# A change to a kernel

A Trainium2 kernel in raw Bass. Each change is traced through the code before it is run; then its result is given, and at the end why.

## The inputs

From the reference program:

~~~python
kernel_name = 'mk_macaron_d2_jaxref_r8_3252b5'
~~~

The reference program's inputs, by name, type and shape:

~~~text
L0_attn_x: float32 [16, 256, 128]
L0_attn_w_qkv: float32 [384, 128]
L0_attn_w_gated: float32 [128, 128]
L0_attn_w_proj: float32 [128, 128]
L0_attn_gn_weight: float32 [128]
L0_attn_gn_bias: float32 [128]
L0_ffn_rW1: float32 [128, 512]
L0_ffn_rb1: float32 [512]
L0_ffn_rW2: float32 [512, 512]
L0_ffn_rb2: float32 [512]
L0_ffn_rW3: float32 [512, 8]
L0_ffn_rb3: float32 [8]
L0_ffn_eW1: float32 [8, 128, 512]
L0_ffn_eb1: float32 [8, 512]
L0_ffn_eW2: float32 [8, 512, 128]
L0_ffn_eb2: float32 [8, 128]
L1_attn_w_qkv: float32 [384, 128]
L1_attn_w_proj: float32 [128, 128]
L1_attn_b_proj: float32 [128]
L1_ffn_wq: float32 [128, 128]
L1_ffn_wk: float32 [128, 128]
L1_ffn_wv: float32 [128, 128]
L1_ffn_wp: float32 [128, 128]
L1_ffn_wo: float32 [128, 128]
L1_ffn_ln1_g: float32 [128]
L1_ffn_ln1_b: float32 [128]
L1_ffn_ln2_g: float32 [128]
L1_ffn_ln2_b: float32 [128]
L1_ffn_sel_w: float32 [128, 32]
L1_ffn_keys: float32 [32, 128, 128]
L1_ffn_values: float32 [32, 128, 128]
~~~

## The kernel

This version passes the check below. Parts that the changes do not touch are left out, as marked.

~~~python
from contextlib import ExitStack
import numpy as np
import concourse.bass as bass
from concourse import mybir
F32 = mybir.dt.float32
F32R = mybir.dt.float32r
BF16 = mybir.dt.bfloat16
U32 = mybir.dt.uint32
ALU = mybir.AluOpType
ACT = mybir.ActivationFunctionType
AX = mybir.AxisListType
P = 128
B, T, C = 16, 256, 128
TT = T // P
H, HD = 16, 8
QUAD = 4
E0, HID, CAP = 8, 512, 40
KH = HID // P
E1, TOPK = 32, 4
# ... lines 20 to 25 stand in the diff
class Ring:
    def __init__(self, psum, filled, emptied, per, banks):
        self.psum, self.filled, self.emptied, self.per, self.banks = psum, filled, emptied, per, banks
    def nth(self, item, k):
        return item[0] * self.per + k + 1
    def bank(self, item, k):
        return self.psum[:, (item[1] * self.per + k) % self.banks, :]
    def done(self, item, k):
        return self.nth(item, k) + self.banks
class Pool_:
    def __init__(self, nc, ctx, tag):
        self.nc, self.ctx, self.tag, self.sems = nc, ctx, tag, []
        ctx.callback(self.clear)
    def clear(self):
        if self.sems:
            self.nc.clear_and_free_semaphores(self.sems)
            self.nc.all_engine_barrier()
    def sb(self, name, shape, dt=F32):
        return self.ctx.enter_context(self.nc.sbuf_tensor(f"{self.tag}_{name}", shape, dt))
    def ps(self, name, shape, dt=F32):
        return self.ctx.enter_context(self.nc.psum_tensor(f"{self.tag}_{name}", shape, dt))
    def sem(self, name):
        self.sems.append(self.nc.alloc_semaphore(f"{self.tag}_{name}"))
        return self.sems[-1]
def is_first(s, at=0):
# ... lines 51 to 53 left out
def before(item, n=1):
# ... lines 55 to 57 left out
def routed_ffn(nc, tag, x_sb, k, w):
    G, GT, NB = B // 2, 4, 4
    S = E0 * CAP
    SW, NW = 2 * CAP, E0 // 2
    XW = NB * CAP
    W = GT * P
    HR, KR = 4, 3
    x_g = x_sb[:, :, :].rearrange("p (g t) c -> p g t c", t=GT)
    with ExitStack() as ctx:
        a = Pool_(nc, ctx, tag)
        xn = a.sb("xn", [P, 2, GT, C])
        stats, mv = a.sb("stats", [P, GT, 6]), a.sb("mv", [P, GT, 2])
        veps, rstd = a.sb("veps", [P, GT]), a.sb("rstd", [P, GT])
        xt = a.sb("xt", [P, W])
# ... lines 72 to 79 left out
        mask = a.sb("mask", [P, GT, E0], BF16)
        off, pos = a.sb("off", [P, GT, E0]), a.sb("pos", [P, GT, E0])
        d = a.sb("d", [P, GT * E0, CAP])
        xd = a.sb("xd", [P, E0, NB, CAP])
# ... lines 84 to 90 stand in the diff
            group, q, e = s - 1, (s - 2) // 2, 4 * (s % 2)
            route, given, expert, closed = s < G, 0 <= group < G, 2 <= s < G + 2, s >= 4 and s % 2 == 0
            if s == 0:
                orders["ra"] += [("x", 0), ("h1", (0, 0)), ("h1", (0, 2))]
                orders["rv"] += [("h1", (0, 1)), ("h1", (0, 3))]
            if given:
                orders["rv"].append(("count", group))
# ... lines 98 to 135 left out
        block = ctx.enter_context(nc.Block())
# ... lines 137 to 139 left out
        def _(sp):
            if w.load is not None:
                w.load(sp)
                w.load_positions(sp)
# ... lines 144 to 711 left out
        self.psum, self.filled, self.emptied, self.banks = psum, filled, emptied, banks
        self.fills = fills
    def _place(self, it, name):
        s, par = it
# ... lines 716 to 720 left out
        at = present.index(name)
# ... lines 722 to 724 left out
    def bank(self, it, name):
        return self.psum[:, self._place(it, name)[1] % self.banks, :]
    def done(self, it, name):
        return self.nth(it, name) + self.banks
class Pipeline:
    LAST = B + 2
# ... lines 731 to 746 left out
def heads_of(v):
    def at(vm, par, t):
        whole = vm[:, par, t, :, :]
        return bass.AP(whole.tensor, whole.offset, [list(whole.ap[0]), [C + HD, QUAD], [QUAD * HD, H // QUAD], [1, HD]])
    return at(*v)
# ... lines 752 to 754 left out
USED = 6 * HD
BOUNCED, LANDED = 16 * 6, 16 * 2
def write_slots(sp, parts, scratch, bounced):
    slots = scratch.rearrange("u n c t -> u c n t")
    sp.dma_start(slots[0, :, 0:3, :], parts[:, 0, 0, :].unsqueeze(1).to_broadcast([P, 3, T])).then_inc(bounced, 16)
    sp.dma_start(slots[0, :, 3:5, :], parts[:, 1, 0, :].unsqueeze(1).to_broadcast([P, 2, T])).then_inc(bounced, 16)
    sp.dma_start(slots[0, :, 5:6, :], parts[:, 2:3, 0, :]).then_inc(bounced, 16)
    sp.dma_start(slots[1, :, 0:3, :], parts[:, 0:3, 1, :]).then_inc(bounced, 16)
    sp.dma_start(slots[1, :, 3:5, :], parts[:, 0:2, 1, :]).then_inc(bounced, 16)
    sp.dma_start(slots[1, :, 5:6, :], parts[:, 0:1, 1, :]).then_inc(bounced, 16)
class Bench:
    def __init__(self, psum, filled, emptied, order, banks=2):
        self.psum, self.filled, self.emptied, self.order, self.banks = psum, filled, emptied, order, banks
        self.place = {item: n for n, item in enumerate(order)}
        self.turn = {}
        for n, (name, i) in enumerate(order):
            self.turn[name, i] = 1 + sum(1 for other, _ in order[:n] if emptied[other] is emptied[name])
    def bank(self, name, i):
        return self.psum[:, self.place[name, i] % self.banks, :]
    def full(self, eng, name, i):
        eng.wait_ge(self.filled, self.place[name, i] + 1)
    def done(self, eng, name, i):
        eng.wait_ge(self.emptied[name], self.turn[name, i])
    def free(self, eng, name, i):
        if self.place[name, i] >= self.banks:
            self.done(eng, *self.order[self.place[name, i] - self.banks])
def stack_parts(sp, parts, scratch, qs, ks, parts_ready, bounced, stacked, passed, sr):
    def step(it, inner=False):
        i, par = it
# ... lines 784 to 799 left out
        for u, dst in enumerate((qs, ks)):
# ... lines 801 to 805 left out
def retention(nc, tag, x_sb, k, io):
    x_b = x_sb[:, :, :].rearrange("p (b t) c -> p b t c", t=TT)
    NS, DB, AR, SB, VB = 16, 3, 3, 5, 4
    LAST = B + 3
    with ExitStack() as ctx:
        a = Pool_(nc, ctx, tag)
        w0, wp = a.sb("w0", [P, 6, C]), a.sb("wp", [P, C])
        rope, causal, group = a.sb("rope", [P, 4, T]), a.sb("causal", [P, P]), a.sb("group", [P, P])
        gnw, gnb = a.sb("gnw", [P, 2]), a.sb("gnb", [P, 1])
        stats, mv = a.sb("stats", [P, TT, 6]), a.sb("mv", [P, TT, 2])
        veps, rstd = a.sb("veps", [P, TT]), a.sb("rstd", [P, TT])
        xn, xt = a.sb("xn", [P, TT, C]), a.sb("xt", [P, T])
        qp, kp = a.sb("qp", [P, 2, T]), a.sb("kp", [P, 2, T])
        qk, rest = a.sb("qk", [P, 2, T]), a.sb("rest", [P, 2, T])
        parts = a.sb("parts", [P, 2, 3, 2, T], BF16)
        qs, ks = k.qs, k.ks
        scratch = nc.dram_tensor(f"{tag}_scratch", (2, 2, 6, P, T), BF16, kind="Internal").ap()
        vm = a.sb("vm", [P, VB, TT, QUAD, C])
# ... lines 824 to 828 left out
        yn, gated = a.sb("yn", [P, T]), a.sb("gated", [P, T])
        ob = a.sb("ob", [P, TT, C])
        y_ps = a.ps("y", [P, 2, 512])
        sd, so = a.ps("sd", [P, DB, QUAD, P]), a.ps("so", [P, QUAD, P])
        order = []
# ... lines 834 to 836 left out
        desk_taken, desk_turned = a.sem("desk_taken"), a.sem("desk_turned")
        emptied = {name: desk_taken for name in ("xt", "o", "gm", "v", "gv", "g")}
        emptied.update(q=desk_turned, k=desk_turned)
        desk = Bench(a.ps("desk", [P, 2, 512]), a.sem("desk_filled"), emptied, order)
# ... lines 841 to 846 left out
        LOADS = 16 * 7
        block = ctx.enter_context(nc.Block())
        def batch(s, lag):
            return s - lag if 0 <= s - lag < B else None
        def at(s, n, slot):
            return batch(s, slot // NS) if n == slot % NS else None
        @block.sync
        def _(sp):
            for dst, src in ((w0[:, :, :], io["w0"].rearrange("p (n c) -> p n c", c=C)), (rope[:, :, :], io["rope"]),
                             (group[:, :], io["group"]), (gnw[:, 0:1], io["gnw"]), (causal[:, :], io["causal"]),
                             (gnb[:, :], io["gnb"]), (wp[:, :], io["w0p"])):
                sp.dma_start(dst, src).then_inc(loaded, 16)
            for i in range(B):
                par = i % 2
                sp.wait_ge(parts_ready, i + 1)
# ... lines 862 to 864 left out
                sp.wait_ge(bounced, (i + 1) * BOUNCED)
                if i:
                    sp.wait_ge(stacked, i * LANDED)
                for u, dst in enumerate((qs, ks)):
                    sp.dma_start(dst[0:USED, par, :, :].rearrange("s h t -> s (h t)"),
                                 scratch[par, u].rearrange("n (d h) t -> (n d) (h t)", h=H)).then_inc(stacked, 16)
            sp.wait_ge(stacked, B * LANDED)
        @block.tensor
        def _(pe):
            def scores(i, r, half):
                par, n = i % 2, (i * QUAD + r) * 2 + half
                if r == 0 and half == 0:
                    pe.wait_ge(stacked, (i + 1) * LANDED)
                if n >= DB:
                    pe.wait_ge(masked, n - DB + 1)
# ... lines 880 to 886 stand in the diff
                    return
                n = i * QUAD + r
                if n:
# ... lines 890 to 896 stand in the diff
                if r == 0:
                    desk.done(pe, "v", i)
                    if i >= 2:
                        pe.wait_ge(yn_ready, i - 1)
                pe.wait_ge(masked, 2 * n + 2)
                pe.wait_ge(copied, n + 1)
                for j in range(QUAD):
                    q = slice(j * QUAD * HD, (j + 1) * QUAD * HD)
# ... lines 905 to 910 left out
                mm.then_inc(av_done, 1)
            def project(s, n):
                i = at(s, n, 6)
                if i is not None:
                    pe.wait_ge(xn_ready, (i + 1) * TT)
# ... lines 916 to 987 left out
            def copy(dst, src):
                return nc.scalar.activation(dst, src, ACT.Copy)
# ... lines 990 to 1065 left out
            def measure(i):
                if i:
                    dve.wait_ge(xn_ready, i * TT)
                for t in range(TT):
                    nc.vector.bn_stats(stats[:, t, :], x_b[:, i, t, :]).then_inc(ln_stats, 1)
                dve.wait_ge(ln_stats, (i + 1) * TT)
                nc.vector.memset(k.idle, 0.0)
                for t in range(TT):
                    last = nc.vector.bn_aggr(mv[:, t, :], stats[:, t, :])
                last.then_inc(ln_aggr, 1)
# ... lines 1076 to 1207 left out
def positions_weights(nc, a, io, w):
    w.selw, w.ln = a.sb("selw", [P, E1]), a.sb("ln", [P, 4])
    w.ws = a.sb("ws", [ROWS, 2, H, C], BF16)
# ... lines 1211 to 1213 left out
    scratch = nc.dram_tensor("wp_scratch", (6, P, C), BF16, kind="Internal").ap()
    def load(sp):
# ... lines 1216 to 1222 left out
        for first, run in RUNS:
            for u in range(2):
                sp.dma_start(w.ws[first * HD:(first + run) * HD, u, :, :].rearrange("s h f -> s (h f)"),
                             slots_of(scratch[u], run, 2 * P * C, C)).then_inc(w.ws_stacked, 16)
        sp.wait_ge(w.small_loaded, w.small_count)
        sp.wait_ge(w.ws_stacked, STACKED)
    def split(dve):
        dve.wait_ge(w.wp_loaded, 16)
        nc.vector.tensor_copy(w.wp_parts[:, 0, :, :], w.wp[:, :, :]).then_inc(w.wp_split, 1)
        dve.wait_ge(w.wp_split, 1)
        nc.vector.tensor_tensor(w.wp_rest[:, :, :], w.wp[:, :, :], w.wp_parts[:, 0, :, :], ALU.subtract)\
            .then_inc(w.wp_split, 1)
        dve.wait_ge(w.wp_split, 2)
        nc.vector.tensor_copy(w.wp_parts[:, 1, :, :], w.wp_rest[:, :, :]).then_inc(w.wp_split, 1)
        dve.wait_ge(w.wp_split, 3)
        nc.vector.tensor_tensor(w.wp_parts[:, 2, :, :], w.wp_rest[:, :, :], w.wp_parts[:, 1, :, :], ALU.subtract)\
            .then_inc(w.wp_split, 1)
    w.load_positions, w.split_positions = load, split
def relative_ffn(nc, tag, x_sb, k, w, io):
    with ExitStack() as ctx:
        a = Pool_(nc, ctx, tag)
        x2t = a.sb("x2t", [P, B * TT, P])
        gates = a.sb("gates", [P, B * TT, E1])
# ... lines 1246 to 1252 stand in the diff
    SB = 2 if rel else 4
    NR, RRS, AHEAD, RAW = 16, 8, 5, 4
    TURN = 2 if rel else 3
    VALUES = TURN + 5
    with ExitStack() as ctx:
        a = Pool_(nc, ctx, tag)
        wq, wo = a.sb("wq", [P, 3, C]), a.sb("wo", [P, C])
        stats, mv = a.sb("stats", [P, TT, 6]), a.sb("mv", [P, TT, 2])
        veps, rstd = a.sb("veps", [P, TT]), a.sb("rstd", [P, TT])
        xn, xt = a.sb("xn", [P, TT, C]), a.sb("xt", [P, T])
        qk, rest = a.sb("qk", [P, 2, T]), a.sb("rest", [P, 2, T])
        parts = a.sb("parts", [P, 2, 3, 2, T], BF16)
        qs, ks = k.qs, k.ks
        scratch = nc.dram_tensor(f"{tag}_scratch", (2, 2, 6, P, T), BF16, kind="Internal").ap()
        vm = a.sb("vm", [P, 2, TT, QUAD, C])
        nm = a.sb("nm", [P, SB, 2])
        zs = a.sb("zs", [P, 2, TT, H])
        pr = a.sb("pr", [P, 4, 2, T])
        pts = a.sb("pts", [P, 2, TT, QUAD, T])
        rz, rz8, rzb = a.sb("rz", [P, TT, H]), a.sb("rz8", [P, TT, H, HD]), a.sb("rzb", [P, T])
        yn, ob = a.sb("yn", [P, T]), a.sb("ob", [P, TT, C])
        if rel:
            src = a.sb("src", [P, B, TT, C])
            pe_t, turn = yn, a.sb("turn", [P, 2, T])
# ... lines 1277 to 1288 left out
            bp = a.sb("bp", [P, C])
        sr = Ring(a.ps("sr", [P, SB, 512]), a.sem("sr_filled"), a.sem("sr_emptied"), NR, SB)
        tr = [Ring(a.ps(f"tr{e}", [P, 1, 512]), a.sem(f"tr{e}_filled"), a.sem(f"tr{e}_emptied"), NR // 2, 1)
              for e in range(2)]
        y_ps = a.ps("y", [P, 512])
        desk = Desk(a.ps("desk", [P, 1, 512]), a.sem("desk_filled"), a.sem("desk_emptied"),
                    [("rz", 3), ("v", 1), ("o", 3), ("xt", 0), ("qk", 0)] + ([("x2t", 3), ("sel", 3)] if rel else []), 1)
# ... lines 1296 to 1309 left out
        block = ctx.enter_context(nc.Block())
# ... lines 1311 to 1323 left out
        LOADS = 16 * (4 if rel else 3)
        @block.sync
        def _(sp):
            sp.dma_start(wq[:, :, :], io["w4" if rel else "w5"].rearrange("p (n c) -> p n c", c=C)).then_inc(loaded, 16)
            sp.dma_start(wo[:, :], io["w4p" if rel else "w5p"]).then_inc(loaded, 16)
            if rel:
                sp.dma_start(pe_t[:, :], io["pe"]).then_inc(loaded, 16)
                sp.dma_start(turn[:, :, :], io["turn"]).then_inc(loaded, 16)
            else:
                sp.dma_start(bp[:, :], io["b5p"].partition_broadcast(P)).then_inc(loaded, 16)
            stack_parts(sp, parts, scratch, qs, ks, parts_ready, bounced, stacked, passed, sr)
        @block.tensor
        def _(pe):
# ... lines 1337 to 1339 left out
            def relate(b, hs):
                if hs == 0:
                    pe.wait_ge(stacked, b[0] * LANDED + LANDED)
                pe.wait_ge(ur.emptied, ur.nth(b, hs))
# ... lines 1344 to 1350 stand in the diff
                r, jj, t = n // QUAD, n // 2 % 2, n % 2
                pe.wait_ge(sr.emptied, sr.nth(b, n))
                if rel and t == 0:
                    pe.wait_ge(rr_lo_ready, b[0] * H + n + 2)
# ... lines 1355 to 1361 stand in the diff
                        nc.tensor.matmul(out, rr_hi[at], pe_hi[:, :], start=False, stop=False)
                        nc.tensor.matmul(out, rr_hi[at], pe_lo[:, :], start=False, stop=False)
                        mm = nc.tensor.matmul(out, rr_lo[at], pe_hi[:, :], start=False, stop=True)
                mm.then_inc(sr.filled, 1)
            def turn_round(b, n):
                ring = tr[n % 2]
                pe.wait_ge(ring.emptied, ring.nth(b, n // 2))
                pe.wait_ge(sr.emptied, sr.done(b, n))
# ... lines 1370 to 1375 left out
            def values(b, r):
                for e in range(2):
                    pe.wait_ge(tr[e].emptied, tr[e].done(b, 2 * r + 1))
                if r == 0 and later_than(b, 1):
                    pe.wait_ge(yn_ready, b[0])
                for st in range(TT):
                    for j in range(QUAD):
                        q = slice(j * QUAD * HD, (j + 1) * QUAD * HD)
                        mm = nc.tensor.matmul(y_ps[q, 0:T], vm[:, b[1], st, r, q], pts[:, r % 2, st, j, :],
                                              start=(r == 0 and st == 0), stop=(r == QUAD - 1 and st == TT - 1),
                                              skip_group_check=True)
# ... lines 1387 to 1474 left out
            def copy(dst, src_):
                return nc.scalar.activation(dst, src_, ACT.Copy)
# ... lines 1477 to 1583 left out
            def measure(i, value, stats_, mv_, stats_sem, aggr_sem, used=None):
                if used is not None and not is_first(i):
                    dve.wait_ge(used, i)
                for t in range(TT):
                    nc.vector.bn_stats(stats_[:, t, :], value(t)).then_inc(stats_sem, 1)
                dve.wait_ge(stats_sem, i * TT + TT)
                nc.vector.memset(k.idle, 0.0)
                for t in range(TT):
                    last = nc.vector.bn_aggr(mv_[:, t, :], stats_[:, t, :])
                last.then_inc(aggr_sem, 1)
# ... lines 1594 to 1607 left out
            def maxima(b, n):
                dve.wait_ge(sr.filled, sr.nth(b, n))
                nc.vector.tensor_reduce(nm[:, n % SB, :], sr.bank(b, n).rearrange("p (x s) -> p x s", x=2), AX.X,
                                        ALU.max, negate=True).then_inc(nm_ready, 1)
# ... lines 1612 to 1781 left out
def mixture(nc, tag, x_sb, k, io, x2t, gates):
    G, GT, HB, RB, GB, SB = 8, 4, 4, 3, 2, 4
    LAG, W = 3, GT * P
# ... lines 1785 to 1788 left out
        full = a.sb("full", [P, SB, CHUNK, P])
# ... lines 1790 to 1797 left out
        yt = a.sb("yt", [P, W])
        scratch = nc.dram_tensor(f"{tag}_gates", (2, E1, W), F32, kind="Internal").ap()
        hr, y_ps = a.ps("hr", [P, HB, 512]), a.ps("y", [P, 2, 512])
        turned, gturned = a.ps("turned", [P, 512]), a.ps("gturned", [P, 512])
# ... lines 1802 to 1807 left out
        block = ctx.enter_context(nc.Block())
# ... lines 1809 to 1980 left out
def constants(nc, a, cst):
# ... lines 1982 to 1984 left out
    half = a.sb("half", [P, 24])
    k.idle = a.sb("idle", [P, 1])[:, :]
    k.ident = table[:, 0:P]
# ... lines 1988 to 1990 left out
    k.gather = table[:, 2 * P + CAP + E0 + E1:2 * P + CAP + 2 * E0 + E1]
    k.tri_bf, k.ones_bf = bf[:, 0:P], bf[:, P:2 * P]
    k.eps, k.minus_half, k.minus_one = half[:, 0:8], half[:, 8:16], half[:, 16:24]
# ... lines 1994 to 2000 stand in the diff
        a = Pool_(nc, ctx, "load")
        table_in, zeroed = a.sem("table_in"), a.sem("zeroed")
        x_t, first = x.rearrange("b (t p) c -> p (b t) c", p=P), 4
        block = ctx.enter_context(nc.Block())
        @block.sync
        def _(sp):
            sp.dma_start(k.table[:, :], k.source).then_inc(table_in, 16)
            sp.dma_start(x_sb[:, 0:first, :], x_t[:, 0:first, :]).then_inc(k.x_first, 16)
            w.load_router(sp)
            sp.dma_start(x_sb[:, first:, :], x_t[:, first:, :]).then_inc(k.x_rest, 16)
        @block.vector
        def _(dve):
            nc.vector.memset(k.ones_bf, 1.0).then_inc(k.loaded, 1)
            nc.vector.memset(k.eps, EPS).then_inc(k.loaded, 1)
            nc.vector.memset(k.minus_half, -0.5).then_inc(k.loaded, 1)
            nc.vector.memset(k.minus_one, -1.0).then_inc(k.loaded, 1)
            dve.wait_ge(table_in, 16)
            nc.vector.tensor_copy(k.tri_bf, k.table[:, P:2 * P]).then_inc(k.loaded, 1)
            dve.sem_inc(k.loaded, 1)
        @block.gpsimd
        def _(pool):
            for n, (tile, rows) in enumerate(((w.ws, slice(32, 64)), (w.ws, slice(64, ROWS)))):
                nc.gpsimd.memset(tile[rows, :, :, :].rearrange("p a h t -> p (a h t)"), 0.0).then_inc(zeroed, 1)
                pool.wait_ge(zeroed, n + 1)
# ... lines 2025 to 2028 left out
        block = ctx.enter_context(nc.Block())
        @block.sync
        def _(sp):
            sp.dma_start(out.rearrange("b (t p) c -> p (b t) c", p=P), x_sb[:, :, :]).then_inc(stored, 16)
            sp.wait_ge(stored, 16)
# ... lines 2034 to 2049 left out
        for dst, src in ((w.rw1, io["rW1"]), (w.rb1[:, :], io["rb1"]), (w.rw2, io["rW2"]),
                         (w.rb2[:, :], io["rb2"]), (w.rw3_in[:, :, :], io["rW3"]),
                         (w.rb3[:, :], io["rb3"].partition_broadcast(P))):
            sp.dma_start(dst, src).then_inc(w.router_loaded, 16)
    def load(sp):
        for dst, src in ((w.ew1[:, :, :], io["eW1"]), (w.eb1[:, :, :], io["eb1"]), (w.eb2[:, :], io["eb2"]),
                         (w.ew2[:, :, :, :], io["eW2"])):
# ... lines 2057 to 2061 left out
def program(nc, io, stages=(1, 2, 3, 4, 5, 6)):
    with ExitStack() as ctx:
        a = Pool_(nc, ctx, "all")
        x_sb = a.sb("x", [P, B * TT, C])
# ... lines 2066 to 2085 left out
def shape_tables():
    i = np.arange(P)
    cst = np.concatenate([np.eye(P), (i[:, None] < i[None, :]).astype(float), np.tile(np.arange(CAP), (P, 1)),
                          np.tile(np.arange(E0), (P, 1)), np.tile(np.arange(E1), (P, 1)),
                          (i[:, None] % 32 == np.arange(E0)[None, :]).astype(float)], 1)
    half = np.arange(0, HD, 2)
# ... lines 2092 to 2094 left out
    rope = np.stack([np.cos(freq) * scale, np.sin(freq) * scale * sign, np.cos(freq) / scale,
                     np.sin(freq) / scale * sign])
    gamma = (1.0 - 2.0 ** (-5.0 - np.arange(H)))[None, :, None, None]
    power = (np.arange(T) - T // 2)[None, None, None, :]
    rope = np.repeat(rope.transpose(2, 0, 1), H, 0).reshape(HD, H, 4, T)
    rope = np.concatenate([rope[:, :, 0:2] * gamma ** power * HD ** -0.5, rope[:, :, 2:4] * gamma ** -power], 2).reshape(P, 4, T)
    causal = (i[:, None] <= i[None, :]).astype(float)
    group = np.kron(np.eye(H), np.full((HD, HD), 1.0 / HD))
    w = 1.0 / 10000.0 ** (np.arange(0, C, 2) / C)
    ang = w[:, None] * np.arange(T)[None, :]
# ... lines 2105 to 2115 stand in the diff
    out = {
        "x": v["L0_attn_x"],
        "rW1": v["L0_ffn_rW1"], "rb1": col(v["L0_ffn_rb1"]),
        "rW2": v["L0_ffn_rW2"].reshape(KH, P, HID).transpose(1, 0, 2), "rb2": col(v["L0_ffn_rb2"]),
        "rW3": v["L0_ffn_rW3"].reshape(KH, P, E0).transpose(1, 0, 2), "rb3": v["L0_ffn_rb3"],
        "eW1": v["L0_ffn_eW1"].transpose(1, 0, 2),
        "eb1": v["L0_ffn_eb1"].reshape(E0, KH, P).transpose(2, 0, 1),
        "eW2": v["L0_ffn_eW2"].reshape(E0, KH, P, C).transpose(2, 0, 1, 3), "eb2": v["L0_ffn_eb2"].T,
# ... lines 2124 to 2130 stand in the diff
        "ln": np.stack([v["L1_ffn_ln1_g"], v["L1_ffn_ln1_b"], v["L1_ffn_ln2_g"], v["L1_ffn_ln2_b"]], 1),
        "selw": v["L1_ffn_sel_w"], "keys": v["L1_ffn_keys"].transpose(1, 0, 2),
        "values": v["L1_ffn_values"].transpose(1, 0, 2),
# ... lines 2134 to 2139 left out
    arrays, io = {}, {}
    for name, a in {**layouts(inputs), **shape_tables()}.items():
        arrays[f"in_{name}"] = np.ascontiguousarray(a)
        io[name] = nc.dram_tensor(f"in_{name}", a.shape, mybir.dt.from_np(a.dtype), kind="ExternalInput").ap()
# ... lines 2144 to 2146 left out
~~~

## The check

Each version is built for the chip and then run in the instruction-level simulator with its race detector on. The run must end, and the outputs must be finite and agree with the reference within bounds. A version can fail by a data race, a semaphore race, a deadlock, NaN or inf, wrong values, a read of memory that it has not written, or a refusal by the build. The simulator fills memory that was never written with NaN and refuses most reads of bytes that still belong to an earlier tile.

## Change 1, to the kernel above

~~~diff
--- before.py
+++ after.py
@@ -20,6 +20,7 @@
 EPS = 1e-5
 SLOTS = 6
 ROWS = 96
+KROWS = ROWS + 3 * H // 2
 QSLOT = (0, 0, 0, 1, 1, 2)
 KSLOT = (0, 1, 2, 0, 1, 0)
 RUNS = ((0, 3), (3, 2), (5, 1))
@@ -84,7 +85,7 @@
         hh = w.shared[:, 0:HR * KH * XW].rearrange("p (e j s) -> p e j s", e=HR, j=KH)
         eot = a.sb("eot", [P, NB, E0, CAP])
         eos, own = a.sb("eos", [ROWS, NB, NW, C]), a.sb("gts", [ROWS, GT, NW, P])
-        stack = [k.qs[:, n, :, :].rearrange("p h t -> p (h t)").bitcast(F32) for n in range(2)]
+        stack = [k.qs[0:ROWS, n, :, :].rearrange("p h t -> p (h t)").bitcast(F32) for n in range(2)]
         gts = [stack[0].rearrange("p (t v c) -> p t v c", t=GT, v=NW), own, stack[1].rearrange("p (t v c) -> p t v c", t=GT, v=NW)]
         orders = {"ra": [], "rv": [], "ea": [], "ev": []}
         for s in range(G + 3):
@@ -880,7 +881,7 @@
                 block_ = slice(half * P, (half + 1) * P)
                 for j in range(QUAD):
                     h = j * QUAD + r
-                    mm = nc.tensor.matmul(sd[:, n % DB, j, :], ks[:, par, h, block_], qs[:, par, h, block_], start=True,
+                    mm = nc.tensor.matmul(sd[:, n % DB, j, :], ks[0:ROWS, par, h, block_], qs[0:ROWS, par, h, block_], start=True,
                                           stop=True)
                 mm.then_inc(sd_filled, 1)
                 if half:
@@ -890,7 +891,7 @@
                     pe.wait_ge(copied, n)
                 for j in range(QUAD):
                     h = j * QUAD + r
-                    mm = nc.tensor.matmul(so[:, j, :], ks[:, par, h, 0:P], qs[:, par, h, P:T], start=True, stop=True)
+                    mm = nc.tensor.matmul(so[:, j, :], ks[0:ROWS, par, h, 0:P], qs[0:ROWS, par, h, P:T], start=True, stop=True)
                 mm.then_inc(so_filled, 1)
             def values(i, r):
                 n = i * QUAD + r
@@ -1246,7 +1247,431 @@
         softmax_attention(nc, f"{tag}a", x_sb, k, io, w, x2t, gates)
         mixture(nc, f"{tag}m", x_sb, k, io, x2t, gates)
 def plain_attention(nc, tag, x_sb, k, io):
-    softmax_attention(nc, tag, x_sb, k, io)
+    x_b = x_sb[:, :, :].rearrange("p (b t) c -> p b t c", t=TT)
+    NS, NB, VB, SB, PB = 16, 3, 4, 2, 3
+    SCORES, TURNED = 2 * NS, 3 * NS + 2
+    HALF = H // 2
+    TOP = 3 * HALF
+    MOVED = 16
+    LAST = B + 3
+    with ExitStack() as ctx:
+        a = Pool_(nc, ctx, tag)
+        wq, wo, bp = a.sb("wq", [P, 3, C]), a.sb("wo", [P, C]), a.sb("bp", [P, C])
+        stats, mv = a.sb("stats", [P, TT, 6]), a.sb("mv", [P, TT, 2])
+        veps, rstd = a.sb("veps", [P, TT]), a.sb("rstd", [P, TT])
+        xn, xt = a.sb("xn", [P, TT, C]), a.sb("xt", [P, T])
+        qk, rest = a.sb("qk", [P, 2, T]), a.sb("rest", [P, 2, T])
+        parts = a.sb("parts", [P, 2, 3, 2, T], BF16)
+        q3, k3 = a.sb("q3", [KROWS, H, T], BF16), a.sb("k3", [KROWS, H, T], BF16)
+        scratch = nc.dram_tensor(f"{tag}_scratch", (2, 2, 6, P, T), BF16, kind="Internal").ap()
+        vm = a.sb("vm", [P, VB, TT, QUAD, C])
+        nm, pick = a.sb("nm", [P, 2, TT, HALF]), a.sb("pick", [P, HALF])
+        b1, b2 = a.sb("b1", [P, TT, HALF], BF16), a.sb("b2", [P, TT, HALF], BF16)
+        r1, mf = a.sb("r1", [P, TT, HALF]), a.sb("mf", [P, 2, TT, P])
+        mrow = a.sb("mrow", [TOP, 2, T], BF16)
+        pts = a.sb("pts", [P, 2, TT, QUAD, T])
+        y_sb, rz, yn, ynt = a.sb("y_sb", [P, 2, T]), a.sb("rz", [P, 2, 2 * QUAD, 2]), a.sb("yn", [P, TT, C]), a.sb("ynt", [P, T])
+        ob = a.sb("ob", [P, TT, C])
+        sr, st = a.ps("sr", [P, SB, 512]), a.ps("st", [P, PB, 512])
+        y_ps = a.ps("y", [P, 512])
+        order = []
+        for s in range(LAST + 1):
+            order += [(name, s - lag) for name, lag in (("m1", 3), ("xt", 0), ("v", 0), ("yt", 4), ("qk", 0), ("yb", 4), ("m0", 2),
+                                                       ("o", 4)) if 0 <= s - lag < B]
+        desk_taken, yn_ready = a.sem("desk_taken"), a.sem("yn_ready")
+        emptied = {name: desk_taken for name in ("m0", "m1", "xt", "v", "qk", "yb", "o")}
+        emptied["yt"] = yn_ready
+        desk = Bench(a.ps("desk", [P, 2, 512]), a.sem("desk_filled"), emptied, order)
+        (loaded, wq_scaled, vm_zero, ones_set, third_clear, ln_stats, ln_aggr, ln_veps, ln_rstd, xn_ready, rest0, part1,
+         parts_ready, bounced, stacked, sr_filled, nm_ready, split, mf_clear, st_filled, pr_ready, av_done, y_copied,
+         rz_ready, bias_added, x_done) = [a.sem(n) for n in (
+             "loaded wq_scaled vm_zero ones_set third_clear ln_stats ln_aggr ln_veps ln_rstd xn_ready rest0 part1 "
+             "parts_ready bounced stacked sr_filled nm_ready split mf_clear st_filled pr_ready av_done y_copied "
+             "rz_ready bias_added x_done").split()]
+        moved = [a.sem(f"moved{n}") for n in range(2)]
+        LOADS = 16 * 4
+        block = ctx.enter_context(nc.Block())
+        def queries(i):
+            return k.qs[:, i % NB, :, :] if i % NB < 2 else q3[:, :, :]
+        def keys(i):
+            return k.ks[:, i % NB, :, :] if i % NB < 2 else k3[:, :, :]
+        def batch(s, lag):
+            return s - lag if 0 <= s - lag < B else None
+        def at(s, n, slot):
+            return batch(s, slot // NS) if n == slot % NS else None
+        @block.sync
+        def _(sp):
+            sp.dma_start(wq[:, :, :], io["w5"].rearrange("p (n c) -> p n c", c=C)).then_inc(loaded, 16)
+            sp.dma_start(wo[:, :], io["w5p"]).then_inc(loaded, 16)
+            sp.dma_start(bp[:, :], io["b5p"].partition_broadcast(P)).then_inc(loaded, 16)
+            sp.dma_start(pick[:, :], io["pick"]).then_inc(loaded, 16)
+            def move(i, half):
+                desk.done(sp, f"m{half}", i)
+                if i:
+                    sp.wait_ge(moved[half], i * MOVED)
+                sp.dma_start(queries(i)[ROWS:KROWS, half * HALF:(half + 1) * HALF, :],
+                             mrow[0:TOP, half, :].unsqueeze(1).to_broadcast([TOP, HALF, T])).then_inc(moved[half], 16)
+            for s in range(B + 3):
+                if 0 <= s - 3 < B:
+                    move(s - 3, 1)
+                if 0 <= s - 2 < B:
+                    move(s - 2, 0)
+                if s < B:
+                    if s >= 1:
+                        sp.wait_ge(stacked, s * LANDED)
+                    sp.wait_ge(parts_ready, s + 1)
+                    write_slots(sp, parts[:, s % 2], scratch[s % 2], bounced)
+                    if s == 2:
+                        sp.wait_ge(third_clear, 4)
+                    if s >= NB:
+                        sp.wait_ge(st_filled, (s - NB + 1) * NS)
+                    sp.wait_ge(bounced, (s + 1) * BOUNCED)
+                    for u, dst in enumerate((queries(s), keys(s))):
+                        sp.dma_start(dst[0:USED, :, :].rearrange("s h t -> s (h t)"),
+                                     scratch[s % 2, u].rearrange("n (d h) t -> (n d) (h t)", h=H)).then_inc(stacked, 16)
+            sp.wait_ge(stacked, B * LANDED)
+            for half in range(2):
+                sp.wait_ge(moved[half], B * MOVED)
+        @block.tensor
+        def _(pe):
+            def scores(i, n):
+                r, jj, t = n // QUAD, n // 2 % 2, n % 2
+                g = i * NS + n
+                if n == 0:
+                    pe.wait_ge(stacked, (i + 1) * LANDED)
+                if g >= SB:
+                    pe.wait_ge(nm_ready, g - SB + 1)
+                for x in range(2):
+                    h = QUAD * r + 2 * jj + x
+                    mm = nc.tensor.matmul(sr[:, g % SB, x * T:(x + 1) * T], queries(i)[0:ROWS, h, t * P:(t + 1) * P],
+                                          keys(i)[0:ROWS, h, :], start=True, stop=True)
+                mm.then_inc(sr_filled, 1)
+            def turned(i, m):
+                r, jj, t = m // QUAD, m // 2 % 2, m % 2
+                g = i * NS + m
+                if g == 0:
+                    pe.wait_ge(ones_set, 6)
+                if m % (NS // 2) == 0:
+                    pe.wait_ge(moved[m * 2 // NS], (i + 1) * MOVED)
+                if g >= PB:
+                    pe.wait_ge(pr_ready, g - PB + 1)
+                for x in range(2):
+                    h = QUAD * r + 2 * jj + x
+                    mm = nc.tensor.matmul(st[:, g % PB, x * T:(x + 1) * T], keys(i)[0:KROWS, h, t * P:(t + 1) * P],
+                                          queries(i)[0:KROWS, h, :], start=True, stop=True)
+                mm.then_inc(st_filled, 1)
+            def values(i, r):
+                if r == 0:
+                    desk.done(pe, "v", i)
+                    if i:
+                        pe.wait_ge(y_copied, i)
+                pe.wait_ge(pr_ready, i * NS + (r + 1) * QUAD)
+                for t in range(TT):
+                    for j in range(QUAD):
+                        q = slice(j * QUAD * HD, (j + 1) * QUAD * HD)
+                        mm = nc.tensor.matmul(y_ps[q, r // 2 * T:(r // 2 + 1) * T], vm[:, i % VB, t, r, q], pts[:, r % 2, t, j, :],
+                                              start=(r == 0 and t == 0), stop=(r == QUAD - 1 and t == TT - 1),
+                                              skip_group_check=True)
+                mm.then_inc(av_done, 1)
+            def project(s, n):
+                for half in range(2):
+                    i = at(s, n, SCORES + 11 + half * 8)
+                    if i is not None:
+                        name = f"m{half}"
+                        pe.wait_ge(split, (2 * i + half) * 6 + 6)
+                        desk.free(pe, name, i)
+                        for t in range(TT):
+                            mm = nc.tensor.transpose(desk.bank(name, i)[:, t * P:(t + 1) * P], mf[:, half, t, :], k.ident)
+                        mm.then_inc(desk.filled, 1)
+                i = at(s, n, 4)
+                if i is not None:
+                    pe.wait_ge(xn_ready, (i + 1) * TT)
+                    desk.free(pe, "xt", i)
+                    bank = desk.bank("xt", i)
+                    for t in range(TT):
+                        mm = nc.tensor.transpose(bank[:, t * P:(t + 1) * P], xn[:, t, :], k.ident)
+                    mm.then_inc(desk.filled, 1)
+                i = at(s, n, 6)
+                if i is not None:
+                    if i == 0:
+                        pe.wait_ge(loaded, LOADS)
+                    desk.done(pe, "xt", i)
+                    desk.free(pe, "v", i)
+                    bank = desk.bank("v", i)
+                    for t in range(TT):
+                        mm = nc.tensor.matmul(bank[:, t * P:(t + 1) * P], xt[:, t * P:(t + 1) * P], wq[:, 2, :],
+                                              start=True, stop=True)
+                    mm.then_inc(desk.filled, 1)
+                i = at(s, n, TURNED + 21)
+                if i is not None:
+                    pe.wait_ge(y_copied, i + 1)
+                    desk.free(pe, "yt", i)
+                    bank = desk.bank("yt", i)
+                    for hf in range(2):
+                        for t in range(TT):
+                            o = (hf * TT + t) * P
+                            mm = nc.tensor.transpose(bank[:, o:o + P], y_sb[:, hf, t * P:(t + 1) * P], k.ident)
+                    mm.then_inc(desk.filled, 1)
+                i = at(s, n, 8)
+                if i is not None:
+                    if i == 0:
+                        pe.wait_ge(wq_scaled, 1)
+                    desk.free(pe, "qk", i)
+                    bank = desk.bank("qk", i)
+                    for u in range(2):
+                        mm = nc.tensor.matmul(bank[:, u * T:(u + 1) * T], wq[:, u, :], xt[:, :], start=True, stop=True)
+                    mm.then_inc(desk.filled, 1)
+                i = at(s, n, TURNED + 24)
+                if i is not None:
+                    pe.wait_ge(yn_ready, i + 1)
+                    desk.free(pe, "yb", i)
+                    bank = desk.bank("yb", i)
+                    for t in range(TT):
+                        mm = nc.tensor.transpose(bank[:, t * P:(t + 1) * P], yn[:, t, :], k.ident)
+                    mm.then_inc(desk.filled, 1)
+                i = at(s, n, TURNED + 27)
+                if i is not None:
+                    desk.done(pe, "yb", i)
+                    desk.free(pe, "o", i)
+                    bank = desk.bank("o", i)
+                    for t in range(TT):
+                        mm = nc.tensor.matmul(bank[:, t * P:(t + 1) * P], ynt[:, t * P:(t + 1) * P], wo[:, :],
+                                              start=True, stop=True)
+                    mm.then_inc(desk.filled, 1)
+            pe.wait_ge(k.loaded, k.loaded_count)
+            for s in range(LAST + 1):
+                for n in range(NS):
+                    i = batch(s, 2)
+                    if i is not None:
+                        scores(i, n)
+                    project(s, n)
+                    for m in range(NS):
+                        i = at(s, n, TURNED + m)
+                        if i is not None:
+                            turned(i, m)
+                    for r in range(QUAD):
+                        i = at(s, n, TURNED + 6 + 4 * r)
+                        if i is not None:
+                            values(i, r)
+        @block.scalar
+        def _(act):
+            def copy(dst, src):
+                return nc.scalar.activation(dst, src, ACT.Copy)
+            def exponentials(i, m):
+                r, jj, t = m // QUAD, m // 2 % 2, m % 2
+                g, R = i * NS + m, i * QUAD + r
+                act.wait_ge(st_filled, g + 1)
+                if m % QUAD == 0 and R >= 2:
+                    act.wait_ge(av_done, R - 1)
+                nc.scalar.activation(pts[:, r % 2, t, 2 * jj:2 * jj + 2, :].rearrange("p x t -> p (x t)"), st[:, g % PB, :],
+                                     ACT.Exp).then_inc(pr_ready, 1)
+            def pick_rows():
+                act.wait_ge(loaded, LOADS)
+                for n, tile in enumerate((k.ks[ROWS:KROWS, 0, :, :], k.ks[ROWS:KROWS, 1, :, :], k3[ROWS:KROWS, :, :])):
+                    for half in range(2):
+                        copy(tile[:, half * HALF:(half + 1) * HALF, :],
+                             pick[ROWS:KROWS, :].unsqueeze(2).to_broadcast([TOP, HALF, T])).then_inc(ones_set, 1)
+            def small(s, n):
+                for half in range(2):
+                    i = at(s, n, SCORES + 12 + half * 8)
+                    if i is not None:
+                        desk.full(act, f"m{half}", i)
+                        if i:
+                            act.wait_ge(moved[half], i * MOVED)
+                        copy(mrow[0:TOP, half, :], desk.bank(f"m{half}", i)[0:TOP, 0:T]).then_inc(desk_taken, 1)
+                i = at(s, n, 5)
+                if i is not None:
+                    desk.full(act, "xt", i)
+                    if i:
+                        desk.full(act, "qk", i - 1)
+                    copy(xt[:, :], desk.bank("xt", i)[:, 0:T]).then_inc(desk_taken, 1)
+                i = at(s, n, TURNED + 19)
+                if i is not None:
+                    act.wait_ge(av_done, (i + 1) * QUAD)
+                    if i:
+                        desk.full(act, "yt", i - 1)
+                    copy(y_sb[:, :, :].rearrange("p h t -> p (h t)"), y_ps[:, :]).then_inc(y_copied, 1)
+                i = at(s, n, 7)
+                if i is not None:
+                    desk.full(act, "v", i)
+                    if i == 0:
+                        act.wait_ge(vm_zero, 3)
+                    if i >= VB:
+                        act.wait_ge(av_done, (i - VB + 1) * QUAD)
+                    for t in range(TT):
+                        last = copy(heads_of((vm, i % VB, t)),
+                                    desk.bank("v", i)[:, t * P:(t + 1) * P].rearrange("p (j r d) -> p r j d", r=QUAD, d=HD))
+                    last.then_inc(desk_taken, 1)
+                i = at(s, n, 9)
+                if i is not None:
+                    desk.full(act, "qk", i)
+                    if i:
+                        act.wait_ge(rest0, i)
+                    if i >= 2:
+                        act.wait_ge(bounced, (i - 1) * BOUNCED)
+                    copy(parts[:, i % 2, 0, :, :], desk.bank("qk", i).rearrange("p (u t) -> p u t", u=2))
+                    copy(qk[:, :, :].rearrange("p u t -> p (u t)"), desk.bank("qk", i)).then_inc(desk_taken, 1)
+                    if i == 1:
+                        pick_rows()
+                i = at(s, n, TURNED + 25)
+                if i is not None:
+                    desk.full(act, "yb", i)
+                    if i:
+                        desk.full(act, "o", i - 1)
+                    copy(ynt[:, :], desk.bank("yb", i)[:, 0:T]).then_inc(desk_taken, 1)
+                i = at(s, n, TURNED + 28)
+                if i is not None:
+                    desk.full(act, "o", i)
+                    if i:
+                        act.wait_ge(x_done, i)
+                    copy(ob[:, :, :].rearrange("p t c -> p (t c)"), desk.bank("o", i)[:, 0:T]).then_inc(desk_taken, 1)
+            for s in range(LAST + 1):
+                for n in range(NS):
+                    small(s, n)
+                    for m in range(NS):
+                        i = at(s, n, TURNED + 1 + m)
+                        if i is not None:
+                            exponentials(i, m)
+        @block.vector
+        def _(dve):
+            def measure(i):
+                if i:
+                    dve.wait_ge(xn_ready, i * TT)
+                for t in range(TT):
+                    nc.vector.bn_stats(stats[:, t, :], x_b[:, i, t, :]).then_inc(ln_stats, 1)
+                dve.wait_ge(ln_stats, (i + 1) * TT)
+                nc.vector.memset(k.idle, 0.0)
+                for t in range(TT):
+                    last = nc.vector.bn_aggr(mv[:, t, :], stats[:, t, :])
+                last.then_inc(ln_aggr, 1)
+            def maxima(i, n):
+                r, jj, t = n // QUAD, n // 2 % 2, n % 2
+                g, q = i * NS + n, 2 * i + r // 2
+                dve.wait_ge(sr_filled, g + 1)
+                if n % (NS // 2) == 0 and q >= 2:
+                    dve.wait_ge(split, (q - 2) * 6 + 3)
+                at_ = r % 2 * QUAD + 2 * jj
+                nc.vector.tensor_reduce(nm[:, r // 2, t, at_:at_ + 2], sr[:, g % SB, :].rearrange("p (x s) -> p x s", x=2), AX.X,
+                                        ALU.max, negate=True).then_inc(nm_ready, 1)
+            def divide(i):
+                desk.full(dve, "yt", i)
+                if i:
+                    desk.full(dve, "yb", i - 1)
+                bank = desk.bank("yt", i).rearrange("p (h g c) -> p h g c", h=2, c=QUAD * HD)
+                for hf in range(2):
+                    last = nc.vector.reciprocal(rz[:, hf, :, :], bank[:, hf, :, 16 * (1 - hf):16 * (1 - hf) + 2])
+                last.then_inc(rz_ready, 1)
+                dve.wait_ge(rz_ready, i + 1)
+                for hf in range(2):
+                    last = nc.vector.tensor_tensor(
+                        yn[:, :, :].rearrange("p t (j c) -> p (t j) c", c=QUAD * HD)[:, :, 16 * hf:16 * hf + 16]
+                        .rearrange("p g (r d) -> p g r d", d=HD),
+                        bank[:, hf, :, 16 * hf:16 * hf + 16].rearrange("p g (r d) -> p g r d", d=HD),
+                        rz[:, hf, :, :].unsqueeze(3).to_broadcast([P, 2 * QUAD, 2, HD]), ALU.mult)
+                last.then_inc(yn_ready, 1)
+            def clear_values():
+                nc.vector.memset(vm[:, :, :, :, :].rearrange("p v t r c -> p (v t r c)"), 0.0).then_inc(vm_zero, 1)
+                dve.wait_ge(vm_zero, 1)
+                whole = vm[:, :, :, :, :]
+                for first in (16, 2 * C):
+                    nc.vector.memset(bass.AP(whole.tensor, whole.offset + first, [list(whole.ap[0]), [QUAD * C, VB * TT], [C + 1, 2],
+                                                                                 [QUAD * HD, QUAD]]), 1.0).then_inc(vm_zero, 1)
+            def clear_third():
+                for tile in (q3, k3):
+                    for rows in (slice(32, 64), slice(64, ROWS)):
+                        nc.vector.memset(tile[rows, :, :].rearrange("p s t -> p (s t)").bitcast(F32), 0.0).then_inc(third_clear, 1)
+            def small(s, n):
+                i = at(s, n, TURNED + 22)
+                if i is not None:
+                    divide(i)
+                i = at(s, n, 11)
+                if i is not None:
+                    dve.wait_ge(rest0, i + 1)
+                    nc.vector.tensor_copy(parts[:, i % 2, 1, :, :], rest[:, :, :]).then_inc(part1, 1)
+                    if i == 0:
+                        clear_values()
+                    if i == 1:
+                        clear_third()
+                i = at(s, n, -NS + 12)
+                if i is not None:
+                    measure(i)
+            dve.wait_ge(k.loaded, k.loaded_count)
+            measure(0)
+            nc.vector.memset(mf[:, :, :, :].rearrange("p h t c -> p (h t c)"), 0.0).then_inc(mf_clear, 1)
+            dve.wait_ge(loaded, LOADS)
+            nc.vector.tensor_scalar(wq[:, 0, :], wq[:, 0, :], float(np.float32(HD ** -0.5)), None, ALU.mult)\
+                .then_inc(wq_scaled, 1)
+            for s in range(LAST + 1):
+                for n in range(NS):
+                    for u in range(NS):
+                        i = at(s, n, SCORES + 1 + u)
+                        if i is not None:
+                            maxima(i, u)
+                    small(s, n)
+        @block.gpsimd
+        def _(pool):
+            def normal(i):
+                pool.wait_ge(ln_aggr, i + 1)
+                nc.gpsimd.tensor_tensor(veps[:, :], mv[:, :, 1], k.eps[:, 0:TT], ALU.add).then_inc(ln_veps, 1)
+                pool.wait_ge(ln_veps, i + 1)
+                nc.gpsimd.tensor_tensor(rstd[:, :], veps[:, :], k.minus_half[:, 0:TT], ALU.pow).then_inc(ln_rstd, 1)
+                pool.wait_ge(ln_rstd, i + 1)
+                if i:
+                    desk.full(pool, "xt", i - 1)
+                for t in range(TT):
+                    nc.gpsimd.tensor_scalar(xn[:, t, :], x_b[:, i, t, :], mv[:, t, 0:1], rstd[:, t:t + 1], ALU.subtract,
+                                            ALU.mult).then_inc(xn_ready, 1)
+            def split_maxima(i, half):
+                q = 2 * i + half
+                pool.wait_ge(nm_ready, i * NS + (half + 1) * (NS // 2))
+                if i:
+                    desk.full(pool, f"m{half}", i - 1)
+                whole = nm[:, half, :, :]
+                first, second, third = (mf[:, half, :, n * HALF:(n + 1) * HALF] for n in range(3))
+                nc.gpsimd.tensor_copy(b1[:, :, :], whole).then_inc(split, 1)
+                pool.wait_ge(split, q * 6 + 1)
+                nc.gpsimd.tensor_tensor(r1[:, :, :], whole, b1[:, :, :], ALU.subtract).then_inc(split, 1)
+                pool.wait_ge(split, q * 6 + 2)
+                nc.gpsimd.tensor_tensor(first, whole, r1[:, :, :], ALU.subtract).then_inc(split, 1)
+                nc.gpsimd.tensor_copy(b2[:, :, :], r1[:, :, :]).then_inc(split, 1)
+                pool.wait_ge(split, q * 6 + 4)
+                nc.gpsimd.tensor_tensor(third, r1[:, :, :], b2[:, :, :], ALU.subtract).then_inc(split, 1)
+                pool.wait_ge(split, q * 6 + 5)
+                nc.gpsimd.tensor_tensor(second, r1[:, :, :], third, ALU.subtract).then_inc(split, 1)
+            def small(s, n):
+                for half in range(2):
+                    i = at(s, n, SCORES + 9 + half * 8)
+                    if i is not None:
+                        if i == 0 and half == 0:
+                            pool.wait_ge(mf_clear, 1)
+                        split_maxima(i, half)
+                i = at(s, n, 10)
+                if i is not None:
+                    desk.done(pool, "qk", i)
+                    nc.gpsimd.tensor_tensor(rest[:, :, :], qk[:, :, :], parts[:, i % 2, 0, :, :], ALU.subtract)\
+                        .then_inc(rest0, 1)
+                i = at(s, n, 12)
+                if i is not None:
+                    pool.wait_ge(part1, i + 1)
+                    nc.gpsimd.tensor_tensor(parts[:, i % 2, 2, :, :], rest[:, :, :], parts[:, i % 2, 1, :, :],
+                                            ALU.subtract).then_inc(parts_ready, 1)
+                i = at(s, n, -NS + 13)
+                if i is not None:
+                    normal(i)
+                i = at(s, n, TURNED + 29)
+                if i is not None:
+                    desk.done(pool, "o", i)
+                    if i == 0:
+                        pool.wait_ge(loaded, LOADS)
+                    nc.gpsimd.tensor_tensor(ob[:, :, :], ob[:, :, :], bp[:, :].unsqueeze(1).to_broadcast([P, TT, C]), ALU.add)\
+                        .then_inc(bias_added, 1)
+                    pool.wait_ge(bias_added, i + 1)
+                    nc.gpsimd.tensor_tensor(x_b[:, i, :, :], x_b[:, i, :, :], ob[:, :, :], ALU.add).then_inc(x_done, 1)
+            pool.wait_ge(k.loaded, k.loaded_count)
+            normal(0)
+            for s in range(LAST + 1):
+                for n in range(NS):
+                    small(s, n)
 def softmax_attention(nc, tag, x_sb, k, io, w=None, x2t_all=None, gates=None):
     rel = w is not None
     x_b = x_sb[:, :, :].rearrange("p (b t) c -> p b t c", t=TT)
@@ -1344,7 +1769,7 @@
                 out = ur.bank(b, hs)
                 h = head_at(hs)
                 for u in range(2):
-                    mm = nc.tensor.matmul(out[:, u * T:(u + 1) * T], w.ws[:, u, h, :], qs[:, b[1], h, :],
+                    mm = nc.tensor.matmul(out[:, u * T:(u + 1) * T], w.ws[:, u, h, :], qs[0:ROWS, b[1], h, :],
                                           start=True, stop=True)
                 mm.then_inc(ur.filled, 1)
             def scores(b, n):
@@ -1355,7 +1780,7 @@
                 for x in range(2):
                     h = (2 * jj + x) * QUAD + r
                     out = sr.bank(b, n)[:, x * T:(x + 1) * T]
-                    mm = nc.tensor.matmul(out, qs[:, b[1], h, t * P:(t + 1) * P], ks[:, b[1], h, :],
+                    mm = nc.tensor.matmul(out, qs[0:ROWS, b[1], h, t * P:(t + 1) * P], ks[0:ROWS, b[1], h, :],
                                           start=True, stop=not rel)
                     if rel:
                         at = (slice(None), (n - t + x) % RRS, slice(t * P, (t + 1) * P))
@@ -1994,7 +2419,7 @@
     k.table, k.bf, k.half, k.source = table, bf, half, cst
     k.loaded, k.loaded_count = a.sem("loaded"), 6
     k.x_first, k.x_rest = a.sem("x_first"), a.sem("x_rest")
-    k.qs, k.ks = a.sb("qs", [ROWS, 2, H, T], BF16), a.sb("ks", [ROWS, 2, H, T], BF16)
+    k.qs, k.ks = a.sb("qs", [KROWS, 2, H, T], BF16), a.sb("ks", [KROWS, 2, H, T], BF16)
     return k
 def load_x(nc, k, x, x_sb, w):
     with ExitStack() as ctx:
@@ -2105,11 +2530,12 @@
     pe = np.concatenate([np.sin(ang), np.cos(ang)], 0)
     turn = np.stack([np.tile(np.cos(ang), (2, 1)), np.concatenate([np.sin(ang), -np.sin(ang)], 0)], 1)
     f = lambda v: np.ascontiguousarray(v, np.float32)
-    return {"cst": f(cst), "rope": f(rope), "causal": f(causal), "group": f(group), "pe": f(pe), "turn": f(turn)}
+    return {"cst": f(cst), "rope": f(rope), "causal": f(causal), "group": f(group), "pe": f(pe), "turn": f(turn), "pick": f(i[:, None] % (H // 2) == np.arange(H // 2)[None, :])}
 def layouts(v):
     v = {n: np.asarray(a) for n, a in v.items()}
     swap = np.arange(C) ^ 1
     dh = np.arange(C).reshape(H, HD).T.reshape(-1)
+    dr = np.arange(C).reshape(QUAD, QUAD, HD).transpose(2, 1, 0).reshape(-1)
     qkv0 = v["L0_attn_w_qkv"].reshape(3, C, C)
     qkv1 = v["L1_attn_w_qkv"].reshape(3, C, C)
     col = lambda a: a.reshape(-1, P).T
@@ -2124,7 +2550,7 @@
         "w0": np.concatenate([qkv0[0][dh].T, qkv0[0][swap][dh].T, qkv0[1][dh].T, qkv0[1][swap][dh].T, v["L0_attn_w_gated"].T,
                               qkv0[2].T], 1),
         "w0p": v["L0_attn_w_proj"].T, "gnw": col(v["L0_attn_gn_weight"]), "gnb": col(v["L0_attn_gn_bias"]),
-        "w5": np.concatenate([qkv1[0][dh].T, qkv1[1][dh].T, qkv1[2].T], 1), "w5p": v["L1_attn_w_proj"].T,
+        "w5": np.concatenate([qkv1[0][dr].T, qkv1[1][dr].T, qkv1[2].T], 1), "w5p": v["L1_attn_w_proj"].T,
         "b5p": v["L1_attn_b_proj"],
         "w4": np.concatenate([v["L1_ffn_wq"][:, dh], v["L1_ffn_wk"][:, dh], v["L1_ffn_wv"]], 1), "w4p": v["L1_ffn_wo"],
         "wp": np.stack([v["L1_ffn_wp"].T[dh], np.roll(v["L1_ffn_wp"], C // 2, 0).T[dh]], 1),
~~~

### Trace

1. Hunks in order.
- `KROWS = ROWS + 3 * H // 2` = 96 + 24 = 120.
- `stack` in `routed_ffn` slices `k.qs[0:ROWS, ...]`.
- `retention`'s two score matmuls slice `[0:ROWS, ...]`.
- `plain_attention` gets its own body: tiles `q3`, `k3`, `vm`, `mf`, `mrow`, `pts` and others; PSUM `sr` (2), `st` (3), `y` (1), `desk` (2); about 28 semaphores; five engine programs.
- `relate` and `scores` of `softmax_attention` slice `[0:ROWS, ...]`.
- `k.qs`, `k.ks` grow to KROWS partitions.
- Tables: new `pick`, new permutation `dr`, `w5` reordered by `dr`.

2. Narrowing slices. Does any old reader of `k.qs`/`k.ks` now see 120 rows? The printed matmul readers all carry `0:ROWS`, and `stack` keeps 96 rows. The per-partition size stays 2·16·256·2 = 16384 bytes, so the taller tiles cost no space. These hunks are consistent.

3. PSUM total. 2 + 3 + 1 + 2 = 8 banks of 2 KiB; the Trainium skill's PSUM page gives 8 per partition. It fits exactly. SBUF for the stage is about 73 KiB: `vm`, `pts` and `q3` plus `k3` at 16 KiB each, the rest smaller. `x` (16 KiB) and `k.qs`, `k.ks` (32 KiB) come on top; the remaining shared tiles are partly left out, so no full sum is formed.

4. Head order. `dr` maps stored column d·16 + r·4 + j to channel j·32 + r·8 + d, so stored head 4r + j is true head 4j + r. `scores` takes `h = QUAD * r + 2 * jj + x`, and `exponentials` writes `pts[:, r % 2, t, 2 * jj:2 * jj + 2, :]`, so j = 2jj + x. `heads_of` places head 4j + r at `vm[..., r, 32j + 8r + d]`. `values` pairs the same r and j. The indices agree.

5. Maximum rows. Row 96 + c of the keys holds `pick[96 + c, h % 8]`, which is 1 where c % 8 equals h % 8. The query rows hold `mrow` row c = 8·part + h % 8, three parts that sum to the negated maximum. `nm`'s index `r % 2 * QUAD + 2 * jj` is also h % 8. Contraction over 120 rows therefore adds the negated maximum once. Partition starts 96 are used for both `pick` and the destination. Legal and correct.

6. Denominators. `clear_values` sets ones at columns 16 (r = 0) and 17 (r = 1), then 0 (r = 2) and 1 (r = 3) of each 32-column group; `divide` reads `16 * (1 - hf)` onward, two columns. They match. `y_ps` uses `start` at r = 0, t = 0 once per quadrant; the PSUM page says this clears the bits of the whole bank for that quadrant, so the first write by r = 2 into columns 256..511 overwrites. Good.

7. Desk order on TensorE. For one s: m1 at n = 3, xt 4, v 6, yt 7 (slot 71), qk 8, yb 10 (slot 74), m0 11, o 13 (slot 77). This equals the `order` list. ScalarE's copies that increment `desk_taken` come at n = 4, 5, 7, 9, 11, 12, 14 for m1, xt, v, qk, yb, m0, o: the same sequence, so `turn` counts are right.

8. First trip, s = 0, engine by engine. Before the loop VectorE runs `measure(0)`, the `mf` memset (`mf_clear`), the wait on `loaded`, and the `wq` scaling (`wq_scaled`). GpSimd runs `normal(0)`, giving `xn_ready` = 2. With B items, the order at s = 0 is xt(0) place 0, v(0) place 1, qk(0) place 2; turns on `desk_taken` are 1, 2, 3.

9. TensorE: n = 4 transposes xt, `desk.filled` = 1. ScalarE: n = 5 copies it, `desk_taken` = 1. TensorE: n = 6 waits `loaded` and xt done, writes v, `desk.filled` = 2. TensorE at n = 8 needs `desk.free(pe, "qk", 0)`: place 2 − 2 = 0 is xt, already taken, so qk is filled too, `desk.filled` = 3.

10. ScalarE at n = 7: `desk.full(act, "v", i)` passes, then `if i == 0: act.wait_ge(vm_zero, 3)`. Who raises `vm_zero`? Only `clear_values`: the full memset (+1) and the two ones memsets (+1 each), total 3. Where is it called? The one call is in VectorE's `small`, under `i = at(s, n, 11)`, after `dve.wait_ge(rest0, i + 1)` and the `parts` copy, `if i == 0: clear_values()`. With i = 0 this is s = 0, n = 11, behind a wait for `rest0` ≥ 1.

11. Who raises `rest0`? Only GpSimd at slot 10: `desk.done(pool, "qk", i)` and then the subtract with `.then_inc(rest0, 1)`. `desk.done` for qk(0) waits `desk_taken` ≥ 3. The increments of `desk_taken` come only from ScalarE's copies: xt gives 1, v gives 2, qk gives 3. The v copy is behind the `vm_zero` wait, and the qk copy at n = 9 follows it in the same engine program.

12. The circle: ScalarE waits `vm_zero` ≥ 3 (value 0); VectorE waits `rest0` ≥ 1 (value 0) before `clear_values`; GpSimd waits `desk_taken` ≥ 3 (value 1). Could VectorE pass the `rest0` wait out of order? The wait stands in its own instruction stream ahead of the memsets, and a semaphore wait holds what follows. Could ScalarE take qk before v? The PSUM page calls ScalarE, VectorE and GpSimd queues strict FIFO, and the `small` loop emits n = 7 before n = 9. Is there another producer? `clear_values` appears nowhere before the loop; `x_done`, `bn` and `moved` increments touch other semaphores. Nothing breaks the circle.

13. Does VectorE do anything else that would free it? At s = 0 its earlier slots are `maxima` (lag 2) and `divide` (lag 4), both absent. `measure(1)` sits at slot −4, n = 12, behind n = 11. So it stops at n = 11 on batch 0. TensorE continues to s = 1, where v(1), at place 4, wants qk(0) taken, and it stops too. SyncE stops at `parts_ready` ≥ 1.

14. Remaining places, briefly. `clear_third` at i = 1 gives `third_clear` = 4 and SyncE waits for it at s = 2: sound on its own. `split` counts 6 per half, with waits +1, +2, +4, +5 inside and 6 for TensorE: sound. `pick_rows` raises `ones_set` six times, waited as 6: sound.

15. Weighing. Steps 10 to 12 form a closed wait cycle in the first batch of the new stage, independent of timing. No earlier failure was found in the narrowed slices; a build refusal over space could precede it, and nothing points there. The forecast is a hang: ScalarE, VectorE and GpSimd will wait on each other for ever in `plain_attention` at s = 0.

Verdict before the run: it deadlocks (chance of passing: 2 in 100).

### Result

The version deadlocked.

~~~text
DeadlockException: Deadlock detected!
simulate(): machine quiescent with 25 timeline(s) still parked — deadlock:
  core 0 I-28192: parked on SemWait { wait: SyncWait { sync_type: semaphore, id: 123, ant_name: Some("a5_parts_ready"), wait_mode: sem_ge_imm, wait_value: Some(1), wait_reg: None }, receive_overhead_ns: 0 }
  core 0 I-28492: parked on SemWait { wait: SyncWait { sync_type: semaphore, id: 120, ant_name: Some("a5_xn_ready"), wait_mode: sem_ge_imm, wait_value: Some(4), wait_reg: None }, receive_overhead_ns: 12 }
  core 0 I-31201: parked on SemWait { wait: SyncWait { sync_type: semaphore, id: 113, ant_name: Some("a5_vm_zero"), wait_mode: sem_ge_imm, wait_value: Some(3), wait_reg: None }, receive_overhead_ns: 8 }
  core 0 I-32211: parked on SemWait { wait: SyncWait { sync_type: semaphore, id: 121, ant_name: Some("a5_rest0"), wait_mode: sem_ge_imm, wait_value: Some(1), wait_reg: None }, receive_overhead_ns: 7 }
[cut]
~~~

## Trying a fix

Steps 10 to 12 found this fault: the parked waits on `a5_vm_zero` (3) and `a5_rest0` (1) are two sides of that circle, and the cut list is likely to hold the third. `clear_values` must run before VectorE's `rest0` wait, so it belongs before the loop.

~~~diff
--- before.py
+++ after.py
@@ -1589,6 +1589,4 @@
                     dve.wait_ge(rest0, i + 1)
                     nc.vector.tensor_copy(parts[:, i % 2, 1, :, :], rest[:, :, :]).then_inc(part1, 1)
-                    if i == 0:
-                        clear_values()
                     if i == 1:
                         clear_third()
@@ -1599,4 +1597,5 @@
             measure(0)
             nc.vector.memset(mf[:, :, :, :].rearrange("p h t c -> p (h t c)"), 0.0).then_inc(mf_clear, 1)
+            clear_values()
             dve.wait_ge(loaded, LOADS)
             nc.vector.tensor_scalar(wq[:, 0, :], wq[:, 0, :], float(np.float32(HD ** -0.5)), None, ALU.mult)\
~~~

`vm_zero` reaches 3 with no wait on another stage's work, so the v copy, the qk copy and `rest0` follow in turn. The count and the tiles stay the same. The risk is a second fault in later batches, which never ran: the desk turns, `moved`, `split` and the third slot's reuse. Their slot numbers were followed through a full period and each wait points to an earlier slot, so passing is likely. Chance of passing: 82 in 100.

The patched version passed the check.

The run confirms that the circle was the only fault the check meets; the patched version was not run on a chip. The patch cures it: `clear_values()` waits only on its own memset. It gives up the clearing's place inside the first step, and `wq_scaled` now follows the two ones memsets. A call after the `wq` scaling, or at the start of n = 11 ahead of the `rest0` wait, would also break the circle.

## Why change 1 failed

The deciding rule comes from the code: a wait cannot stand before the only path to its own increment. Before the change, `plain_attention` only called `softmax_attention`, so the new body's call order did not exist. A chip would hang too (not run); the Trainium skill's hang page names unsatisfiable semaphore waits as a cause.

The trace in hindsight. The forecast of the trace was right, and steps 10 to 12 decided it.

Step 13 is false where it says "TensorE continues to s = 1, where v(1), at place 4, wants qk(0) taken". TensorE stops earlier in s = 1, at n = 4, on `pe.wait_ge(xn_ready, (i + 1) * TT)`, which is 4 while the value is 2, because `normal(1)`, at n = 13, is stuck behind GpSimd's n = 10, and `measure(1)`, which it needs, behind VectorE's n = 11.

Step 1's "about 28 semaphores" is 31 with `desk_taken`, `yn_ready` and `desk_filled`. Step 3's "about 73 KiB" is 72,688 bytes unpadded, about 71 KiB. The first result settles the build doubt of step 15: the program was built and simulated.

To carry over. When one-time initialisation is placed inside a pipelined loop on one engine, follow the waits in front of it back to their increments and check that none depends on work that, in the first trip, stands behind a wait for that initialisation. Work that the waiting engine does before that wait is harmless.
